# Neighbour-attention stage: the final 1x1 convolution and its copy-out spread over the tile loop of the next half-group

A Trainium2 kernel in raw Bass, reviewed for correctness before it was run.

## The reference

~~~python
import numpy as np
import jax
import jax.numpy as jnp
def _softmax(x, axis=-1):
    return jax.nn.softmax(x, axis=axis)
def _gelu(x):
    return jax.nn.gelu(x, approximate=True)
def _silu(x):
    return jax.nn.silu(x)
def _sigmoid(x):
    return jax.nn.sigmoid(x)
def _layernorm(x, axis=-1, eps=1e-05):
    m = jnp.mean(x, axis=axis, keepdims=True)
    v = jnp.var(x, axis=axis, keepdims=True)
    return (x - m) / jnp.sqrt(v + eps)
def _scatter_add(tgt, idx, src, axis=0):
    return tgt.at[idx].add(src)
def _segment_sum(src, seg, n):
    return jax.ops.segment_sum(src, seg, n)
kernel_name = 'mk_conv_preact_d2_conv_nchw64_r2_a839ab'
def setup_inputs(seed: int=0):
    np.random.seed(seed)
    _w = jnp.asarray
    def _rec_inputs():
        import jax
        import jax.numpy as jnp
        _gk = jax.random.key(seed)
        x = -0.0003957 + 1 * jax.random.normal(jax.random.fold_in(_gk, 1), (32, 32, 56, 56), jnp.float32)
        return x
    x = _rec_inputs()
    def _L0_conv_setup():
        import jax, jax.numpy as jnp
        import numpy as np
        K = 3
        STRIDE = 1
        PAD = 1
        C_IN = 32
        C_OUT = 32
        OUT_H = 56
        OUT_W = 56
        IN_DIM = C_IN * K * K
        POSITIONS = OUT_H * OUT_W
        BATCH = 32
        def _unfold(x, k, stride, padding):
            xp = jnp.pad(x, ((0, 0), (0, 0), (padding, padding), (padding, padding)))
            B, C, Hp, Wp = xp.shape
            oh = (Hp - k) // stride + 1
            ow = (Wp - k) // stride + 1
            tiles = [xp[:, :, i:i + stride * oh:stride, j:j + stride * ow:stride] for i in range(k) for j in range(k)]
            patches = jnp.stack(tiles, axis=2)
            return patches.reshape(B, C * k * k, oh * ow)
        key = jax.random.key(seed)
        kx, kw = jax.random.split(key)
        x = jax.random.normal(kx, (BATCH, C_IN, OUT_H, OUT_W), dtype=jnp.float32)
        std = float(np.sqrt(2.0 / IN_DIM))
        weight = jax.random.normal(kw, (C_OUT, POSITIONS, IN_DIM), dtype=jnp.float32) * std
        bias = jnp.zeros((C_OUT, POSITIONS), dtype=jnp.float32)
        return {'x': x, 'weight': weight, 'bias': bias}
    _L0_conv_all = _L0_conv_setup()
    _L0_conv_in = {k: v for k, v in _L0_conv_all.items() if k in ('weight', 'bias')}
    del _L0_conv_all
    def _L1_conv_setup():
        import jax, jax.numpy as jnp
        import numpy as np
        B, C, H, W, K, OUT = (8, 32, 56, 56, 16, 32)
        BN_EPS = 1e-05
        def _pairwise_distance(p):
            inner = -2.0 * jnp.einsum('bnc,bmc->bnm', p, p)
            sq = jnp.sum(p * p, axis=-1, keepdims=True)
            return sq + inner + jnp.swapaxes(sq, 1, 2)
        key = jax.random.key(seed)
        ks = jax.random.split(key, 5)
        return {'x': jax.random.normal(ks[0], (B, C, H, W), jnp.float32), 'W_emb': jax.random.normal(ks[1], (C, C), jnp.float32) * 0.05, 'b_emb': jnp.zeros((C,), jnp.float32), 'W_att': jax.random.normal(ks[2], (2 * C, 1), jnp.float32) * 0.05, 'b_att': jnp.zeros((1,), jnp.float32), 'W_conv': jax.random.normal(ks[3], (2 * C, OUT), jnp.float32) * 0.05, 'b_conv': jnp.zeros((OUT,), jnp.float32), 'gamma': jnp.ones((OUT,), jnp.float32), 'beta': jnp.zeros((OUT,), jnp.float32)}
    _L1_conv_all = _L1_conv_setup()
    _L1_conv_in = {k: v for k, v in _L1_conv_all.items() if k in ('W_emb', 'b_emb', 'W_att', 'b_att', 'W_conv', 'b_conv', 'gamma', 'beta')}
    del _L1_conv_all
    return {'x': x, 'L0_conv_weight': _L0_conv_in['weight'], 'L0_conv_bias': _L0_conv_in['bias'], 'L1_conv_W_emb': _L1_conv_in['W_emb'], 'L1_conv_b_emb': _L1_conv_in['b_emb'], 'L1_conv_W_att': _L1_conv_in['W_att'], 'L1_conv_b_att': _L1_conv_in['b_att'], 'L1_conv_W_conv': _L1_conv_in['W_conv'], 'L1_conv_b_conv': _L1_conv_in['b_conv'], 'L1_conv_gamma': _L1_conv_in['gamma'], 'L1_conv_beta': _L1_conv_in['beta']}
def reference(x, L0_conv_weight, L0_conv_bias, L1_conv_W_emb, L1_conv_b_emb, L1_conv_W_att, L1_conv_b_att, L1_conv_W_conv, L1_conv_b_conv, L1_conv_gamma, L1_conv_beta):
    import jax
    import jax.numpy as jnp
    def _L0_conv_ref(x, weight, bias):
        import jax, jax.numpy as jnp
        import numpy as np
        K = 3
        STRIDE = 1
        PAD = 1
        C_IN = 32
        C_OUT = 32
        OUT_H = 56
        OUT_W = 56
        IN_DIM = C_IN * K * K
        POSITIONS = OUT_H * OUT_W
        BATCH = 32
        def _unfold(x, k, stride, padding):
            xp = jnp.pad(x, ((0, 0), (0, 0), (padding, padding), (padding, padding)))
            B, C, Hp, Wp = xp.shape
            oh = (Hp - k) // stride + 1
            ow = (Wp - k) // stride + 1
            tiles = [xp[:, :, i:i + stride * oh:stride, j:j + stride * ow:stride] for i in range(k) for j in range(k)]
            patches = jnp.stack(tiles, axis=2)
            return patches.reshape(B, C * k * k, oh * ow)
        B = x.shape[0]
        patches = _unfold(x, K, STRIDE, PAD)
        patches = patches.transpose(0, 2, 1)
        out = jnp.einsum('bpi,opi->bop', patches, weight)
        out = out + bias[None, :, :]
        return out.reshape(B, C_OUT, OUT_H, OUT_W)
    def _L1_conv_ref(x, W_emb, b_emb, W_att, b_att, W_conv, b_conv, gamma, beta):
        import jax, jax.numpy as jnp
        import numpy as np
        B, C, H, W, K, OUT = (8, 32, 56, 56, 16, 32)
        BN_EPS = 1e-05
        def _pairwise_distance(p):
            inner = -2.0 * jnp.einsum('bnc,bmc->bnm', p, p)
            sq = jnp.sum(p * p, axis=-1, keepdims=True)
            return sq + inner + jnp.swapaxes(sq, 1, 2)
        b, c, h, w = x.shape
        n = h * w
        pts = x.reshape(b, c, n).transpose(0, 2, 1)
        p = jax.lax.stop_gradient(pts)
        p = p / jnp.maximum(jnp.linalg.norm(p, axis=1, keepdims=True), 1e-12)
        dist = _pairwise_distance(p)
        _, nn_idx = jax.lax.top_k(-dist, K)
        bidx = jnp.arange(b)[:, None, None]
        nbr = pts[bidx, nn_idx]
        e = pts @ W_emb + b_emb
        e_n = nbr @ W_emb + b_emb
        cat = jnp.concatenate([jnp.broadcast_to(e[:, :, None, :], e_n.shape), e_n], axis=-1)
        logits = jax.nn.leaky_relu(cat @ W_att + b_att, negative_slope=0.1)
        attn = jax.nn.softmax(logits, axis=2)
        agg = jnp.sum(nbr * attn, axis=2)
        hfeat = jnp.concatenate([pts, agg], axis=-1)
        y = hfeat @ W_conv + b_conv
        mu = jnp.mean(y, axis=(0, 1))
        var = jnp.var(y, axis=(0, 1))
        y = (y - mu) / jnp.sqrt(var + BN_EPS) * gamma + beta
        y = jax.nn.relu(y)
        y = y + pts
        return y.transpose(0, 2, 1).reshape(b, -1, h, w)
    def _gn(v, G=32, eps=1e-05):
        B_, C_, H_, W_ = v.shape
        g = v.reshape(B_, G, C_ // G, H_, W_)
        m = jnp.mean(g, axis=(2, 3, 4), keepdims=True)
        s = jnp.var(g, axis=(2, 3, 4), keepdims=True)
        return ((g - m) / jnp.sqrt(s + eps)).reshape(v.shape)
    def _ln_c(v, eps=1e-06):
        m = jnp.mean(v, axis=1, keepdims=True)
        s = jnp.var(v, axis=1, keepdims=True)
        return (v - m) / jnp.sqrt(s + eps)
    def _ln_t(v, eps=1e-05):
        m = jnp.mean(v, axis=-1, keepdims=True)
        s = jnp.var(v, axis=-1, keepdims=True)
        return (v - m) / jnp.sqrt(s + eps)
    def _to_tokens(v):
        B_, C_, H_, W_ = v.shape
        return v.reshape(B_, C_, H_ * W_).transpose(0, 2, 1)
    def _from_tokens(t, like):
        B_, C_, H_, W_ = like.shape
        return t.transpose(0, 2, 1).reshape(B_, C_, H_, W_)
    x = x + _L0_conv_ref(_gn(x), L0_conv_weight, L0_conv_bias)
    x = x + _L1_conv_ref(_gn(x), L1_conv_W_emb, L1_conv_b_emb, L1_conv_W_att, L1_conv_b_att, L1_conv_W_conv, L1_conv_b_conv, L1_conv_gamma, L1_conv_beta)
    return x
_drawn_inputs = setup_inputs
def setup_inputs(seed=0):
    import zlib
    import numpy as np
    out = dict(_drawn_inputs(seed))
    spreads = {'L0_conv_bias': (0.0, 0.1),
     'L1_conv_b_emb': (0.0, 0.8),
     'L1_conv_b_conv': (0.0, 0.8),
     'L1_conv_gamma': (1.0, 0.2),
     'L1_conv_beta': (0.0, 0.286)}
    factors = {'L1_conv_W_emb': 8.0, 'L1_conv_W_att': 8.0}
    for name, (base, spread) in spreads.items():
        noise = np.random.default_rng([zlib.crc32(name.encode()), seed]).standard_normal(out[name].shape)
        drawn = base * np.exp(spread * noise) if base else spread * noise
        out[name] = jnp.asarray(drawn.astype(out[name].dtype))
    for name, factor in factors.items():
        out[name] = (out[name] * factor).astype(out[name].dtype)
    return out
~~~

## The kernel before

This version passed the check below.

Parts that the change does not touch are left out, as marked.

~~~python
from contextlib import ExitStack
import concourse.bass as bass
from concourse import mybir
FP32 = mybir.dt.float32
U32 = mybir.dt.uint32
ALU = mybir.AluOpType
ACT = mybir.ActivationFunctionType
AX = mybir.AxisListType
BATCH, C, H, W = 32, 32, 56, 56
N = H * W
K = 3
IN_DIM = C * K * K
NEIGHBOURS = 16
P = 128
PER = P // C
GROUPS = BATCH // PER
HP, WP = H + 2, W + 2
EPS = 1e-5
CH = 448
NCH = N // CH
QN = N // PER
QH = H // PER
ROWLEN = C + 2
TCOLS = 112
TSTEP = N // TCOLS
# ... lines 26 to 28 left out
def normalise_input(nc, x, xg):
    x_rows = x.rearrange("b c h w -> (b c) (h w)")
    with ExitStack() as stack:
        enter = stack.enter_context
        x_in = enter(nc.sbuf_tensor("x_in", [P, 2, N], FP32))
        padded = enter(nc.sbuf_tensor("padded", [P, 2, H, WP], FP32))
        stats = enter(nc.sbuf_tensor("stats", [P, 2, NCH, 6], FP32))
        moments = enter(nc.sbuf_tensor("moments", [P, 2, 2], FP32))
        std = enter(nc.sbuf_tensor("std", [P, 2], FP32))
        scale = enter(nc.sbuf_tensor("scale", [P, 2], FP32))
        shift = enter(nc.sbuf_tensor("shift", [P, 2], FP32))
        eps = enter(nc.sbuf_tensor("eps", [P, 1], FP32))
        zero_row = enter(nc.sbuf_tensor("zero_row", [C, BATCH * WP], FP32))
        x_loaded0 = enter(nc.semaphore("n0_x_loaded0"))
        x_loaded1 = enter(nc.semaphore("n0_x_loaded1"))
        cleared = enter(nc.semaphore("n0_cleared"))
        chain = enter(nc.semaphore("n0_chain"))
        moments_ready = enter(nc.semaphore("n0_moments_ready"))
        std_ready = enter(nc.semaphore("n0_std_ready"))
        coef_ready = enter(nc.semaphore("n0_coef_ready"))
        normed = enter(nc.semaphore("n0_normed"))
        border_stored = enter(nc.semaphore("n0_border"))
        stored0 = enter(nc.semaphore("n0_stored0"))
        stored1 = enter(nc.semaphore("n0_stored1"))
# ... lines 53 to 112 left out
def convolve(nc, weight, xg, conv):
    SLOTS = 4
    CHUNKS = W // (2 * SLOTS)
    KC = K * C
    with ExitStack() as stack:
        enter = stack.enter_context
        windows = enter(nc.sbuf_tensor("windows", [KC, 2, PER, BATCH * WP], FP32))
        w_in = enter(nc.sbuf_tensor("w_in", [P, 2, SLOTS, IN_DIM], FP32))
        w_turned = enter(nc.sbuf_tensor("w_turned", [KC, 4, K * P], FP32))
        conv_sb = enter(nc.sbuf_tensor("conv_sb", [P, BATCH, QN], FP32))
        ident = enter(nc.sbuf_tensor("ident_c", [P, P], FP32))
        w_ps = enter(nc.psum_tensor("w_ps", [P, 2, 512], FP32))
        conv_ps = enter(nc.psum_tensor("conv_ps", [P, 2, SLOTS, P], FP32))
        ident_ready = enter(nc.semaphore("c_ident"))
        win0 = enter(nc.semaphore("c_win0"))
        win1 = enter(nc.semaphore("c_win1"))
        w0 = enter(nc.semaphore("c_w0"))
        w1 = enter(nc.semaphore("c_w1"))
        turned = enter(nc.semaphore("c_turned"))
        wt_ready = enter(nc.semaphore("c_wt_ready"))
        multiplied = enter(nc.semaphore("c_multiplied"))
        copied = enter(nc.semaphore("c_copied"))
        out_stored = enter(nc.semaphore("c_out"))
        passed = enter(nc.semaphore("c_passed"))
# ... lines 137 to 140 left out
        TURN_FREE, WT_FREE, MUL_FREE, COPY_FREE = 2 * SLOTS, 2, 2 * W, 2
# ... lines 142 to 227 left out
def prepare(nc, x, conv, bias, W_emb, W_att, feat, unit, base, half_sq, table):
    conv_rows, base_rows = conv.rearrange("b c n -> (b c) n"), base.rearrange("b c n -> (b c) n")
    x_rows = x.rearrange("b c h w -> (b c) (h w)")
    TBANK = 3
    TBANKS = -(-TSTEP // TBANK)
    TRING = 4
    TW = PER * ROWLEN
    STORES = 2 + 3 * PER
    with ExitStack() as stack:
        enter = stack.enter_context
        x1_sb = enter(nc.sbuf_tensor("x1_sb", [P, 2, N], FP32))
        x_sb = enter(nc.sbuf_tensor("x_sb", [P, 2, N], FP32))
        feat_sb = enter(nc.sbuf_tensor("feat_sb", [P, 2, N], FP32))
        unit_sb = enter(nc.sbuf_tensor("unit_sb", [P, 2, N], FP32))
        squares = enter(nc.sbuf_tensor("squares", [P, N], FP32))
        bias_sb = enter(nc.sbuf_tensor("bias_sb", [P, N], FP32))
        table_sb = enter(nc.sbuf_tensor("table_sb", [TCOLS, 2, PER, TSTEP, ROWLEN], FP32))
        half_sb = enter(nc.sbuf_tensor("half_sb", [PER, N], FP32))
        stats = enter(nc.sbuf_tensor("stats_p", [P, NCH, 6], FP32))
        small = enter(nc.sbuf_tensor("small", [P, 2, 8], FP32))
        eps = enter(nc.sbuf_tensor("eps_p", [P, 1], FP32))
        halves = enter(nc.sbuf_tensor("halves", [P, PER], FP32))
        to_table = enter(nc.sbuf_tensor("to_table", [P, PER, ROWLEN], FP32))
        w_emb_t = enter(nc.sbuf_tensor("w_emb_t", [C, PER, C], FP32))
        w_att = enter(nc.sbuf_tensor("w_att", [C, 2], FP32))
        half_ps = enter(nc.psum_tensor("half_ps", [P, 4, 512], FP32))
        table_ps = enter(nc.psum_tensor("table_ps", [P, TRING, 512], FP32))
        const_loaded = enter(nc.semaphore("p_const"))
        cleared = enter(nc.semaphore("p_cleared"))
        shares_made = enter(nc.semaphore("p_shares"))
        const_ready = enter(nc.semaphore("p_ready"))
        chain = enter(nc.semaphore("p_chain"))
        chain_act = enter(nc.semaphore("p_chain_act"))
        loaded0 = enter(nc.semaphore("p_loaded0"))
        loaded1 = enter(nc.semaphore("p_loaded1"))
        stored0 = enter(nc.semaphore("p_stored0"))
        stored1 = enter(nc.semaphore("p_stored1"))
        moments_ready = enter(nc.semaphore("p_moments"))
        std_ready = enter(nc.semaphore("p_std"))
        coef_ready = enter(nc.semaphore("p_coef"))
        feat_ready = enter(nc.semaphore("p_feat"))
        norm_ready = enter(nc.semaphore("p_norm"))
        rnorm_ready = enter(nc.semaphore("p_rnorm"))
        unit_ready = enter(nc.semaphore("p_unit"))
        squares_ready = enter(nc.semaphore("p_squares"))
        base_ready = enter(nc.semaphore("p_base"))
        half_made = enter(nc.semaphore("p_half_made"))
        half_ready = enter(nc.semaphore("p_half"))
        table_made = enter(nc.semaphore("p_table_made"))
        table_ready = enter(nc.semaphore("p_table"))
# ... lines 278 to 283 left out
        def _(sp):
# ... lines 285 to 292 left out
            with sp.Fori(0, GROUPS // 2) as i:
                for par in range(2):
                    g = i * 2 + par
                    sp.wait_ge(feat_ready, g + 1)
                    for b in range(PER):
                        sp.dma_start(feat[:, bass.ds((g * PER + b) * N, N)], feat_sb[C * b:C * (b + 1), par, :]).then_inc(stored[par], 16)
                    sp.wait_ge(base_ready, g + 1)
                    sp.dma_start(base_rows[bass.ds(g * P, P), :], x_sb[:, par, :]).then_inc(stored[par], 16)
                    sp.wait_ge(unit_ready, g + 1)
                    for b in range(PER):
                        sp.dma_start(unit[:, bass.ds((g * PER + b) * N, N)], unit_sb[C * b:C * (b + 1), par, :]).then_inc(stored[par], 16)
                    sp.wait_ge(table_ready, g * TBANKS + (TBANKS + 1))
                    for b in range(PER):
                        sp.dma_start(table[bass.ds((g * PER + b) * N, N), :].rearrange("(p k) c -> p (k c)", k=TSTEP),
                                       table_sb[:, par, b, :, :].rearrange("p k c -> p (k c)")).then_inc(stored[par], 16)
                    sp.wait_ge(half_ready, g * 2 + 3)
                    sp.dma_start(half_sq[bass.ds(g * PER * N, PER * N)].rearrange("(b n) -> b n", n=N), half_sb[:, :]).then_inc(stored[par], 16)
            for par in range(2):
                sp.wait_ge(stored[par], 16 * STORES * (GROUPS // 2 + 1))
        @block.vector
        def _(dve):
# ... lines 314 to 328 left out
            with dve.Fori(0, GROUPS // 2) as i:
                for par in range(2):
# ... lines 331 to 337 left out
                    for c in range(NCH):
                        nc.vector.bn_stats(stats[:, c, :], x1_g[:, c * CH:(c + 1) * CH]).then_inc(chain, 1)
                    dve.wait_ge(chain, 2 + NCH)
                    nc.vector.bn_aggr(small[:, par, mean:var + 1], stats[:].rearrange("p a b -> p (a b)")).then_inc(moments_ready, 1)
                    dve.wait_ge(std_ready, g + 1)
                    nc.vector.reciprocal(col(par, scale), col(par, std)).then_inc(chain, 1)
                    dve.wait_ge(chain, 3 + NCH)
                    nc.vector.scalar_tensor_tensor(col(par, shift), col(par, mean), -1.0, col(par, scale),
                                                   ALU.mult, ALU.mult).then_inc(coef_ready, 1)
                    dve.wait_ge(norm_ready, g + 1)
                    nc.vector.tensor_scalar_max(col(par, rnorm), col(par, norm), 1e-12).then_inc(chain, 1)
                    dve.wait_ge(chain, 4 + NCH)
                    nc.vector.reciprocal(col(par, rnorm), col(par, rnorm)).then_inc(rnorm_ready, 1)
                    for t in range(TBANKS):
# ... lines 352 to 359 left out
        def _(act):
            act.wait_ge(const_ready, 1)
            with act.Fori(0, GROUPS // 2) as i:
                for par in range(2):
# ... lines 364 to 367 left out
                    nc.scalar.activation(feat_sb[:, par, :], x1_sb[:, par, :], ACT.Identity, bias=col(par, shift),
                                         scale=col(par, scale)).then_inc(feat_ready, 1)
                    act.wait_ge(half_made, g * NCH + 1)
                    act.wait_ge(feat_ready, g + 1)
                    nc.scalar.activation(squares[:, :], feat_sb[:, par, :], ACT.Square,
# ... lines 373 to 384 left out
                    for c0, n in ((0, 4), (4, 3)):
                        act.wait_ge(half_made, g * NCH + (c0 + n + 1))
                        nc.scalar.activation(half_sb[:, c0 * CH:(c0 + n) * CH].rearrange("p (a b) -> p a b", b=CH),
                                             half_ps[0:PER, 0:n, 0:CH], ACT.Copy).then_inc(half_ready, 1)
                    act.sem_clear(chain_act)
        @block.tensor
        def _(pe):
            pe.wait_ge(const_loaded, 16 * (2 * PER + 2))
            nc.tensor.matmul(half_ps[:, 0, 0:2], w_emb_t[:].rearrange("k b c -> k (b c)"), w_att[:], start=True, stop=True).then_inc(shares_made, 1)
            pe.sem_inc(half_made, 1)
            pe.wait_ge(const_ready, 1)
            with pe.Fori(0, GROUPS // 2) as i:
                for par in range(2):
# ... lines 398 to 411 left out
                    for c in range(NCH):
                        pe.wait_ge(half_ready, g * 2 + (1 if c < 4 else 2))
                        nc.tensor.matmul(half_ps[0:PER, c % 4, 0:CH], halves[:], squares[:, c * CH:(c + 1) * CH],
                                         start=True, stop=True).then_inc(half_made, 1)
        @block.gpsimd
        def _(pool):
# ... lines 418 to 422 left out
            with pool.Fori(0, GROUPS // 2) as i:
                for par in range(2):
                    g = i * 2 + par
                    pool.wait_ge(stored[par], (i + 1) * (16 * STORES))
                    pool.dma_start(x1_sb[:, par, :], conv_rows[bass.ds(g * P, P), :]).then_inc(loaded[par], 16)
                    pool.dma_start(x_sb[:, par, :], x_rows[bass.ds(g * P, P), :]).then_inc(loaded[par], 16)
                    pool.wait_ge(feat_ready, g + 1)
                    nc.gpsimd.tensor_tensor(x_sb[:, par, :], x1_sb[:, par, :], feat_sb[:, par, :], ALU.add).then_inc(base_ready, 1)
TILES = PER * N // P
HALF_TILES = TILES // 2
TAIL = N % P
FULL = N // P
ROW_LAG = 1
ATT_LAG = 3
EXP_LAG = 4
TURN_LAG = 4
PEEL = 4
def each_tile(engine, body, between):
    def start(g, half):
        for k in range(half * HALF_TILES, half * HALF_TILES + PEEL):
            body(g, k, k % 2, k // 2, 2 * half)
        between(g, half)
    def others(g, half):
        first, b = half * HALF_TILES, 2 * half
        for k0, count, batch in ((first + PEEL, FULL - PEEL, b), (first + FULL, 1, None), (first + FULL + 1, FULL, b + 1)):
            if batch is None:
                body(g, k0, k0 % 2, k0 // 2, (b, b + 1))
                continue
            with engine.Fori(0, count // 2) as i:
                for u in range(2):
                    k = k0 + u
                    body(g, i * 2 + k, k % 2, i + k // 2, batch)
    def rest(g):
        others(g, 0)
        start(g, 1)
        others(g, 1)
    start(0, 0)
    with engine.Fori(0, GROUPS - 1) as g:
        rest(g)
        start(g + 1, 0)
    rest(GROUPS - 1)
def begun(g, k, lag):
    return not (isinstance(g, int) and isinstance(k, int) and g * TILES + k < lag)
def earlier(k, lag):
    return k - lag + TILES if isinstance(k, int) and k < lag else k - lag
def attend(nc, feat, unit, half_sq, table, W_emb, b_emb, W_att, b_att, W_conv, b_conv, y):
    BANK = 512
    BANKS = [(c, min(BANK, N - c)) for c in range(0, N, BANK)]
    NB = len(BANKS)
    LAST = NB * BANK
    KD = C + 2
    F0 = 64
    LOADS = 4
    COLS = PER * N
    H8 = NEIGHBOURS // 2
    PART = 224
    PARTS = N // PART
    PASSED = NEIGHBOURS
    FLAG = LAST + BANK - 1
    NEVER = -3.0e38
    ALL = GROUPS * TILES
    OWN_LAG = 2
    with ExitStack() as stack:
        enter = stack.enter_context
        queries = enter(nc.sbuf_tensor("queries", [KD, 2, P], FP32))
        points = enter(nc.sbuf_tensor("points", [KD, COLS], FP32))
        hidden = enter(nc.sbuf_tensor("hidden", [F0 + C, COLS], FP32))
        scores = enter(nc.sbuf_tensor("scores", [P, 2, N], FP32))
        found = enter(nc.sbuf_tensor("found", [P, PARTS, H8], FP32))
        rest = enter(nc.sbuf_tensor("rest", [P, PARTS * H8], FP32))
        best = enter(nc.sbuf_tensor("best", [P, NEIGHBOURS + 1], FP32))
        doubt = enter(nc.sbuf_tensor("doubt", [P, 2], FP32))
        ones = enter(nc.sbuf_tensor("ones", [P, 1], FP32))
        doubts = enter(nc.sbuf_tensor("doubts", [1, 1], U32))
        place = enter(nc.sbuf_tensor("place", [P, NEIGHBOURS], U32))
        placed = enter(nc.sbuf_tensor("placed", [P, NEIGHBOURS], FP32))
        swap = enter(nc.sbuf_tensor("swap", [P, NEIGHBOURS], FP32))
        own_place = enter(nc.sbuf_tensor("own_place", [P, TILES], FP32))
        own_number = enter(nc.sbuf_tensor("own_number", [P, TILES], U32))
        row = enter(nc.sbuf_tensor("row", [P, 2, NEIGHBOURS], U32))
        batch_row = enter(nc.sbuf_tensor("batch_row", [P, TILES], FP32))
        near = enter(nc.sbuf_tensor("near", [P, 2, NEIGHBOURS, ROWLEN], FP32))
        own = enter(nc.sbuf_tensor("own", [P, TILES, ROWLEN], FP32))
        logit = enter(nc.sbuf_tensor("logit", [P, 2, 2, NEIGHBOURS], FP32))
        top = enter(nc.sbuf_tensor("top", [P, 1], FP32))
        expd = enter(nc.sbuf_tensor("expd", [P, 2, NEIGHBOURS], FP32))
        total = enter(nc.sbuf_tensor("total", [P, 2], FP32))
        inverse = enter(nc.sbuf_tensor("inverse", [P, 1], FP32))
        attn = enter(nc.sbuf_tensor("attn", [P, NEIGHBOURS], FP32))
        weighted = enter(nc.sbuf_tensor("weighted", [P, NEIGHBOURS, C], FP32))
        summed = enter(nc.sbuf_tensor("summed", [P, 2, C], FP32))
        y_sb = enter(nc.sbuf_tensor("y_sb", [C, 2, N], FP32))
        ident = enter(nc.sbuf_tensor("ident_a", [P, P], FP32))
        emb_bias = enter(nc.sbuf_tensor("emb_bias", [C + 1, 1], FP32))
        spread = enter(nc.sbuf_tensor("spread", [C + 1, P], FP32))
        att_own = enter(nc.sbuf_tensor("att_own", [C + 1, 1], FP32))
        att_other = enter(nc.sbuf_tensor("att_other", [C + 1, 1], FP32))
        att_bias = enter(nc.sbuf_tensor("att_bias", [P, 1], FP32))
        to_y = enter(nc.sbuf_tensor("to_y", [F0 + C, C], FP32))
        ps = enter(nc.psum_tensor("psum", [P, 8 * BANK], FP32))
        cleared = enter(nc.semaphore("a_cleared"))
        const_loaded = enter(nc.semaphore("a_const"))
        spread_ready = enter(nc.semaphore("a_spread"))
        bias_made = enter(nc.semaphore("a_bias"))
        const_ready = enter(nc.semaphore("a_ready"))
        ident_ready = enter(nc.semaphore("a_ident"))
        half0_loaded = enter(nc.semaphore("a_half0"))
        half1_loaded = enter(nc.semaphore("a_half1"))
        scored = enter(nc.semaphore("a_scored"))
        scores_in = enter(nc.semaphore("a_scores_in"))
        staged0 = enter(nc.semaphore("a_staged0"))
        staged1 = enter(nc.semaphore("a_staged1"))
        scores_free = enter(nc.semaphore("a_scores_free"))
        doubt_ready = enter(nc.semaphore("a_doubt"))
        doubts_made = enter(nc.semaphore("a_doubts_made"))
        doubts_in = enter(nc.semaphore("a_doubts_in"))
        own_in = enter(nc.semaphore("a_own_in"))
        numbered = enter(nc.semaphore("a_numbered"))
        rows_ready = enter(nc.semaphore("a_rows_ready"))
        near_free = enter(nc.semaphore("a_near_free"))
        pool_passed = enter(nc.semaphore("a_pool_passed"))
        pe_passed = enter(nc.semaphore("a_pe_passed"))
        dve_passed = enter(nc.semaphore("a_dve_passed"))
        near0a = enter(nc.semaphore("a_near0a"))
        near0b = enter(nc.semaphore("a_near0b"))
        near1a = enter(nc.semaphore("a_near1a"))
        near1b = enter(nc.semaphore("a_near1b"))
        logits_ready = enter(nc.semaphore("a_logits"))
        exp_ready = enter(nc.semaphore("a_exp"))
        summed_ready = enter(nc.semaphore("a_summed"))
        sums_turned = enter(nc.semaphore("a_turned"))
        sums_in = enter(nc.semaphore("a_sums_in"))
        y_made = enter(nc.semaphore("a_y_made"))
        y_in = enter(nc.semaphore("a_y_in"))
        y_stored0 = enter(nc.semaphore("a_y_stored0"))
        y_stored1 = enter(nc.semaphore("a_y_stored1"))
        chain = enter(nc.semaphore("a_chain"))
# ... lines 560 to 562 left out
        STAGE_FREE, SCORES_FREE, BANKS_FREE, NEAR_FREE, SUMMED_FREE, SUMS_FREE, Y_FREE = 2 * NB, 2, NB, 2, 2, 4, 1
        YG = PER * NCH
        half_sq_row = half_sq.rearrange("(o n) -> o n", o=1)
        @block.sync
        def _(sp):
            sp.wait_ge(cleared, 9)
            with nc.allow_non_contiguous_dma(reason="a few small weights"):
# ... lines 570 to 572 left out
                sp.dma_start(att_other[0:C, :], W_att[C:2 * C, :]).then_inc(const_loaded, 16)
                sp.dma_start(to_y[0:C, :], W_conv[0:C, :]).then_inc(const_loaded, 16)
                sp.dma_start(to_y[C:C + 1, :], b_conv.rearrange("(o k) -> o k", o=1)).then_inc(const_loaded, 16)
                sp.dma_start(to_y[F0:F0 + C, :], W_conv[C:2 * C, :]).then_inc(const_loaded, 16)
            def load_half(g, half):
                sp.wait_ge(y_made, g * YG + (half + 1) * (YG // 2))
                cols = slice(half * 2 * N, (half + 1) * 2 * N)
                at = bass.ds(g * COLS + half * 2 * N, 2 * N)
                sp.dma_start(points[0:C, cols], unit[:, at]).then_inc(half_loaded[half], 16)
                sp.dma_start(hidden[0:C, cols], feat[:, at]).then_inc(half_loaded[half], 16)
                sp.dma_start(points[C:C + 1, cols], half_sq_row[:, at]).then_inc(half_loaded[half], 16)
                with nc.allow_non_contiguous_dma(reason="a table row for each partition"):
                    sp.dma_start(own[:, half * HALF_TILES:(half + 1) * HALF_TILES, :],
                                 table[at, :].rearrange("(k p) c -> p k c", p=P)).then_inc(half_loaded[half], 16)
            def body(g, k, par, pair, batch):
                tile = g * TILES + k
                sp.wait_ge(scored, tile * NB + (STAGE_FREE - NB))
                sp.dma_start(queries[0:C, par, :], unit[:, bass.ds(tile * P, P)]).then_inc(staged[par], 16)
                sp.dma_start(queries[C + 1:C + 2, par, :], half_sq_row[:, bass.ds(tile * P, P)]).then_inc(staged[par], 16)
            def between(g, half):
                if half == 0:
                    load_half(g, 1)
# ... lines 595 to 599 left out
        def _(pool):
            nc.gpsimd.iota(own_number[:], [[P, TILES]], base=0, channel_multiplier=1).then_inc(numbered, 1)
            pool.wait_ge(cleared, 9)
            nc.gpsimd.affine_select(out=ident[:], in_=ident[:], compare_op=ALU.not_equal, fill=1.0, base=0,
                                    pattern=[[-1, P]], channel_multiplier=1).then_inc(ident_ready, 1)
            with pool.Fori(0, GROUPS * TILES // 2) as i:
                for par in range(2):
# ... lines 607 to 609 left out
                    for j in range(1, NEIGHBOURS):
                        pool.indirect_dma_start(near[:, par, j, :], None, table[:, :],
                                                bass.IndirectOffsetOnAxis(ap=row[:, par, j:j + 1], axis=0)).then_inc(near_in[par][j // H8], 16)
        @block.tensor
        def _(pe):
# ... lines 615 to 618 left out
            nc.tensor.matmul(ps[:, 0:1], spread[:], att_own[:], start=True, stop=False)
            nc.tensor.matmul(ps[:, 0:1], spread[:], att_other[:], start=False, stop=True).then_inc(bias_made, 1)
            pe.wait_ge(const_ready, 1)
            pe.wait_ge(ident_ready, 1)
# ... lines 623 to 629 left out
            def turn(tile, par):
                pe.wait_ge(summed_ready, tile + 1)
                pe.wait_ge(sums_in, tile + SUMS_FREE)
                nc.tensor.transpose(ps[0:C, LAST:LAST + P], summed[:, par, :], ident[:]).then_inc(sums_turned, 1)
            def convolve_1x1(g, half):
                pe.wait_ge(sums_in, g * TILES + ((half + 1) * HALF_TILES + SUMS_FREE))
                for c in range(2 * NCH):
                    at = half * 2 * N + c * CH
                    pe.wait_ge(y_in, g * YG + (half * (YG // 2) + c + Y_FREE))
                    nc.tensor.matmul(ps[0:C, LAST:LAST + CH], to_y[:], hidden[:, at:at + CH],
                                     start=True, stop=True).then_inc(y_made, 1)
                gate(pe, y_in, g * YG + ((half + 1) * (YG // 2) + Y_FREE), pe_passed)
            def body(g, k, par, pair, batch):
                tile = g * TILES + k
                if isinstance(k, int) and k in (0, HALF_TILES):
                    gate(pe, half_loaded[k // HALF_TILES], g * (16 * LOADS) + 16 * LOADS, pe_passed)
                pe.wait_ge(staged[par], (g * (TILES // 2) + pair) * 32 + 32)
                parts = [(0, P, batch)] if isinstance(batch, int) else [(0, TAIL, batch[0]), (TAIL, P - TAIL, batch[1])]
                for c, (at, width) in enumerate(BANKS):
                    gate(pe, scores_in, tile * NB + (c + 1), pe_passed)
                    for r0, rows, b in parts:
                        last = nc.tensor.matmul(ps[r0:r0 + rows, at:at + width], queries[:, par, r0:r0 + rows],
                                                points[:, b * N + at:b * N + at + width], start=True, stop=True)
                    last.then_inc(scored, 1)
                if begun(g, k, 1):
                    add_doubts(tile - 1)
                if begun(g, k, TURN_LAG):
                    turn(tile - TURN_LAG, (par + TURN_LAG) % 2)
            def between(g, half):
                if half:
                    convolve_1x1(g, 0)
                elif not isinstance(g, int):
                    convolve_1x1(g - 1, 1)
            each_tile(pe, body, between)
            add_doubts(ALL - 1)
            for tile in range(ALL - TURN_LAG, ALL):
                turn(tile, tile % 2)
            convolve_1x1(GROUPS - 1, 1)
        @block.scalar
        def _(act):
            act.sem_inc(scores_in, BANKS_FREE)
# ... lines 671 to 674 left out
            act.wait_ge(bias_made, 1)
            nc.scalar.activation(att_bias[:], ps[:, 0:1], ACT.Copy).then_inc(const_ready, 1)
            def copy_doubts(tile):
                act.wait_ge(doubts_made, tile + 1)
                nc.scalar.activation(doubts[:], ps[0:1, FLAG:FLAG + 1], ACT.Copy).then_inc(doubts_in, 1)
            def copy_own(tile, k, par):
                act.wait_ge(near_free, tile + 1)
                nc.scalar.activation(near[:, par, 0:1, :], own[:, bass.ds(k, 1), :], ACT.Copy).then_inc(own_in, 1)
            def exponentiate(tile, par):
                act.wait_ge(logits_ready, tile + 1)
                nc.scalar.activation(expd[:, par, :], logit[:, par, 1, :], ACT.Exp,
                                     accum_out=total[:, par:par + 1]).then_inc(exp_ready, 1)
            def finish(tile, k):
                act.wait_ge(sums_turned, tile + (1 + SUMMED_FREE))
                nc.scalar.activation(hidden[F0:F0 + C, bass.ds(k * P, P)], ps[0:C, LAST:LAST + P],
                                     ACT.Copy).then_inc(sums_in, 1)
            def store_y(g, half):
                for b in range(2):
                    act.wait_ge(y_stored[b], g * 32 + (half + 1) * 16)
                    for c in range(NCH):
                        made = half * (YG // 2) + b * NCH + c + 1
                        act.wait_ge(y_made, g * YG + (made + YG))
                        nc.scalar.activation(y_sb[:, b, c * CH:(c + 1) * CH], ps[0:C, LAST:LAST + CH], ACT.Copy).then_inc(y_in, 1)
                    act.wait_ge(y_in, g * YG + (made + Y_FREE))
                    act.dma_start(y[bass.ds(g * PER + (2 * half + b), 1), :, :].rearrange("o c n -> (o c) n"),
                                  y_sb[:, b, :]).then_inc(y_stored[b], 16)
            def body(g, k, par, pair, batch):
                tile = g * TILES + k
                if begun(g, k, EXP_LAG):
                    exponentiate(tile - EXP_LAG, (par + EXP_LAG) % 2)
                act.wait_ge(scores_free, tile + (SCORES_FREE - 1))
                for c, (at, width) in enumerate(BANKS):
                    act.wait_ge(scored, tile * NB + (c + 1 + STAGE_FREE))
                    nc.scalar.activation(scores[:, par, at:at + width], ps[:, at:at + width], ACT.Copy).then_inc(scores_in, 1)
                if begun(g, k, 1):
                    copy_doubts(tile - 1)
                if begun(g, k, TURN_LAG):
                    finish(tile - TURN_LAG, earlier(k, TURN_LAG))
                if begun(g, k, OWN_LAG):
                    copy_own(tile - OWN_LAG, earlier(k, OWN_LAG), par)
            def between(g, half):
                if half:
                    store_y(g, 0)
                elif not isinstance(g, int):
# ... lines 719 to 724 left out
                finish(ALL - lag, TILES - lag)
                if lag > OWN_LAG:
                    copy_own(ALL - (lag - OWN_LAG), TILES - (lag - OWN_LAG), lag % 2)
            store_y(GROUPS - 1, 1)
            for b in range(2):
                act.wait_ge(y_stored[b], 16 + 32 * GROUPS)
        @block.vector
        def _(dve):
# ... lines 733 to 740 left out
            nc.vector.memset(points[C:C + 2, :], -1.0).then_inc(cleared, 1)
            nc.vector.memset(hidden[C:F0, :], 1.0).then_inc(cleared, 1)
            dve.wait_ge(const_loaded, 16 * 7)
            dve.wait_ge(chain, 1)
            nc.vector.tensor_scalar(spread[:], spread[:], emb_bias[:, 0:1], None, ALU.mult).then_inc(spread_ready, 1)
            dve.sem_clear(chain)
            for k0, k1, rows, b in ((0, FULL + 1, slice(0, P), 0), (FULL, FULL + 1, slice(TAIL, P), 1),
                                    (FULL + 1, HALF_TILES, slice(0, P), 1)):
                for half in range(2):
                    at = half * HALF_TILES
                    if rows.start:
                        dve.wait_ge(chain, 2)
                    nc.vector.memset(batch_row[rows, at + k0:at + k1], float((2 * half + b) * N)).then_inc(chain, 1)
            dve.wait_ge(numbered, 1)
            dve.wait_ge(chain, 6)
# ... lines 756 to 759 left out
            steps = [0]
            def step(instruction):
                instruction.then_inc(chain, 1)
                steps[0] += 1
                return steps[0]
            def clear_chain():
                dve.wait_ge(chain, steps[0])
                dve.sem_clear(chain)
                steps[0] = 0
# ... lines 769 to 777 left out
            def rows_out(n, k, par):
                dve.wait_ge(chain, n)
                nc.vector.scalar_tensor_tensor(row[:, par, :], placed[:], batch_row[:, bass.ds(k, 1)], swap[:],
                                               ALU.add, ALU.add).then_inc(rows_ready, 1)
            def await_near(par, pair):
                for part, count in zip(near_in[par], (H8 - 1, H8)):
                    gate(dve, part, pair * (16 * count) + 16 * count, dve_passed)
# ... lines 785 to 811 left out
                dve.sem_inc(near_free, 1)
                dve.wait_ge(sums_turned, tile + (SUMMED_FREE - 1))
                nc.vector.tensor_reduce(summed[:, par, :], weighted[:].rearrange("p k c -> p c k"), AX.X, ALU.add).then_inc(summed_ready, 1)
            def body(g, k, par, pair, batch):
                tile = g * TILES + k
                rows_due, attention_due = begun(g, k, ROW_LAG), begun(g, k, ATT_LAG)
                row_k, att_k, other = earlier(k, ROW_LAG), earlier(k, ATT_LAG), 1 - par
# ... lines 819 to 835 left out
                if attention_due:
                    await_near(other, g * (TILES // 2) + pair - 2 + par)
                if rows_due:
                    rows_out(n, row_k, other)
# ... lines 840 to 885 left out
                steps[0] += 3
                dve.wait_ge(chain, steps[0])
                dve.sem_inc(scores_free, 1)
                clear_chain()
                if isinstance(k, int) and k == 0 and not isinstance(g, int):
                    dve.wait_ge(rows_ready, g * TILES)
                    step(nc.vector.tensor_scalar(batch_row[:], batch_row[:], float(PER * N), None, ALU.add))
                    clear_chain()
# ... lines 894 to 903 left out
def normalise_output(nc, y, base, gamma, beta, out):
# ... lines 905 to 907 left out
    with ExitStack() as stack:
        enter = stack.enter_context
        y_all = enter(nc.sbuf_tensor("y_all", [P, GROUPS, N], FP32))
        base_sb = enter(nc.sbuf_tensor("base_sb", [P, 4, N], FP32))
        stats = enter(nc.sbuf_tensor("stats_o", [P, GROUPS * NCH, 6], FP32))
        moments = enter(nc.sbuf_tensor("moments_o", [P, 2], FP32))
        small = enter(nc.sbuf_tensor("small_o", [P, 8], FP32))
        affine = enter(nc.sbuf_tensor("affine", [P, 2], FP32))
        average = enter(nc.sbuf_tensor("average", [P, P], FP32))
        average_ps = enter(nc.psum_tensor("average_ps", [P, 2], FP32))
        cleared = enter(nc.semaphore("o_cleared"))
        const_loaded = enter(nc.semaphore("o_const"))
        average_ready = enter(nc.semaphore("o_average"))
        chain = enter(nc.semaphore("o_chain"))
        averaged = enter(nc.semaphore("o_averaged"))
        std_ready = enter(nc.semaphore("o_std"))
        coef_ready = enter(nc.semaphore("o_coef"))
        relu_ready = enter(nc.semaphore("o_relu"))
        added = enter(nc.semaphore("o_added"))
        y_loaded = [enter(nc.semaphore(f"o_y{g}")) for g in range(GROUPS)]
        base_loaded = [enter(nc.semaphore(f"o_b{g}")) for g in range(GROUPS)]
        stored = [enter(nc.semaphore(f"o_s{g}")) for g in range(GROUPS)]
# ... lines 930 to 957 left out
        def _(dve):
            steps = [0]
            def link(instruction):
                steps[0] += 1
                instruction.then_inc(chain, 1)
                dve.wait_ge(chain, steps[0])
            link(nc.vector.memset(col(eps), EPS))
            for g in range(GROUPS):
                dve.wait_ge(y_loaded[g], 16)
                for c in range(NCH):
                    nc.vector.bn_stats(stats[:, g * NCH + c, :], y_all[:, g, c * CH:(c + 1) * CH]).then_inc(chain, 1)
                    steps[0] += 1
            dve.wait_ge(chain, steps[0])
# ... lines 971 to 1006 left out
def build(nc, x, weight, bias, W_emb, b_emb, W_att, b_att, W_conv, b_conv, gamma, beta, out):
    xg = nc.dram_tensor("xg", [C, HP, BATCH, WP], FP32).ap()
    conv, base, y = (nc.dram_tensor(name, [BATCH, C, N], FP32).ap() for name in ("conv", "base", "y"))
    feat, unit = (nc.dram_tensor(name, [C, BATCH * N], FP32).ap() for name in ("feat", "unit"))
    half_sq = nc.dram_tensor("half_sq", [BATCH * N], FP32).ap()
    table = nc.dram_tensor("table", [BATCH * N, ROWLEN], FP32).ap()
# ... lines 1013 to 1017 left out
_INS = ["x", "L0_conv_weight", "L0_conv_bias", "L1_conv_W_emb", "L1_conv_b_emb", "L1_conv_W_att", "L1_conv_b_att",
        "L1_conv_W_conv", "L1_conv_b_conv", "L1_conv_gamma", "L1_conv_beta"]
_OUTS = [((BATCH, C, H, W), "float32")]
def kernel(**inputs):
# ... lines 1022 to 1027 left out
    for name in _INS:
        a = _np.ascontiguousarray(inputs[name])
        arrays[f"in_{name}_dram"] = a
        args.append(nc.dram_tensor(f"in_{name}_dram", a.shape, _mybir.dt.from_np(a.dtype), kind="ExternalInput").ap())
    for i, (shape, dtype) in enumerate(_OUTS):
        dt = _mybir.dt.from_np(_np.dtype(dtype))
        args.append(nc.dram_tensor(f"out_{i}_dram", shape, dt, kind="ExternalOutput").ap())
# ... lines 1035 to 1038 left out
~~~

## The change

The old code ran the fourteen 1x1 convolution chunks of a half-group as one burst between tiles, and the score pipeline stood still meanwhile. The new code issues one chunk per tile in the first `Y_STEPS` looped tiles of the following half. TensorE multiplies a chunk right after the tile's transpose, and ScalarE copies it into `y_sb` at the end of the same tile. `each_tile` is rearranged so that `between` (loads and stores) runs after those fourteen tiles. The chunks of the very last half are done after the loop.

~~~diff
--- before.py
+++ after.py
@@ -436,32 +436,39 @@
 ATT_LAG = 3
 EXP_LAG = 4
 TURN_LAG = 4
 PEEL = 4
+Y_STEPS = 2 * NCH
 def each_tile(engine, body, between):
     def start(g, half):
         for k in range(half * HALF_TILES, half * HALF_TILES + PEEL):
-            body(g, k, k % 2, k // 2, 2 * half)
-        between(g, half)
+            body(g, k, k % 2, k // 2, 2 * half, None)
+    def run(g, k0, count, batch, y_half, steps):
+        with engine.Fori(0, count // 2) as i:
+            for u in range(2):
+                k = k0 + u
+                step = None if y_half is None else y_half + ((i * 2 + u) if steps else Y_STEPS,)
+                body(g, i * 2 + k, k % 2, i + k // 2, batch, step)
     def others(g, half):
         first, b = half * HALF_TILES, 2 * half
-        for k0, count, batch in ((first + PEEL, FULL - PEEL, b), (first + FULL, 1, None), (first + FULL + 1, FULL, b + 1)):
-            if batch is None:
-                body(g, k0, k0 % 2, k0 // 2, (b, b + 1))
-                continue
-            with engine.Fori(0, count // 2) as i:
-                for u in range(2):
-                    k = k0 + u
-                    body(g, i * 2 + k, k % 2, i + k // 2, batch)
-    def rest(g):
-        others(g, 0)
+        if half:
+            y_half = (g, 0)
+        else:
+            y_half = None if isinstance(g, int) else (g - 1, 1)
+        run(g, first + PEEL, Y_STEPS, b, y_half, True)
+        between(g, half)
+        run(g, first + PEEL + Y_STEPS, FULL - PEEL - Y_STEPS, b, y_half, False)
+        body(g, first + FULL, (first + FULL) % 2, (first + FULL) // 2, (b, b + 1), None)
+        run(g, first + FULL + 1, FULL, b + 1, None, False)
+    start(0, 0)
+    others(0, 0)
+    with engine.Fori(0, GROUPS - 1) as g:
         start(g, 1)
         others(g, 1)
-    start(0, 0)
-    with engine.Fori(0, GROUPS - 1) as g:
-        rest(g)
         start(g + 1, 0)
-    rest(GROUPS - 1)
+        others(g + 1, 0)
+    start(GROUPS - 1, 1)
+    others(GROUPS - 1, 1)
 def begun(g, k, lag):
     return not (isinstance(g, int) and isinstance(k, int) and g * TILES + k < lag)
 def earlier(k, lag):
     return k - lag + TILES if isinstance(k, int) and k < lag else k - lag
@@ -510,9 +517,9 @@
         inverse = enter(nc.sbuf_tensor("inverse", [P, 1], FP32))
         attn = enter(nc.sbuf_tensor("attn", [P, NEIGHBOURS], FP32))
         weighted = enter(nc.sbuf_tensor("weighted", [P, NEIGHBOURS, C], FP32))
         summed = enter(nc.sbuf_tensor("summed", [P, 2, C], FP32))
-        y_sb = enter(nc.sbuf_tensor("y_sb", [C, 2, N], FP32))
+        y_sb = enter(nc.sbuf_tensor("y_sb", [C, 2 * N], FP32))
         ident = enter(nc.sbuf_tensor("ident_a", [P, P], FP32))
         emb_bias = enter(nc.sbuf_tensor("emb_bias", [C + 1, 1], FP32))
         spread = enter(nc.sbuf_tensor("spread", [C + 1, P], FP32))
         att_own = enter(nc.sbuf_tensor("att_own", [C + 1, 1], FP32))
@@ -583,9 +590,9 @@
                 sp.dma_start(points[C:C + 1, cols], half_sq_row[:, at]).then_inc(half_loaded[half], 16)
                 with nc.allow_non_contiguous_dma(reason="a table row for each partition"):
                     sp.dma_start(own[:, half * HALF_TILES:(half + 1) * HALF_TILES, :],
                                  table[at, :].rearrange("(k p) c -> p k c", p=P)).then_inc(half_loaded[half], 16)
-            def body(g, k, par, pair, batch):
+            def body(g, k, par, pair, batch, y_step):
                 tile = g * TILES + k
                 sp.wait_ge(scored, tile * NB + (STAGE_FREE - NB))
                 sp.dma_start(queries[0:C, par, :], unit[:, bass.ds(tile * P, P)]).then_inc(staged[par], 16)
                 sp.dma_start(queries[C + 1:C + 2, par, :], half_sq_row[:, bass.ds(tile * P, P)]).then_inc(staged[par], 16)
@@ -630,17 +637,12 @@
             def turn(tile, par):
                 pe.wait_ge(summed_ready, tile + 1)
                 pe.wait_ge(sums_in, tile + SUMS_FREE)
                 nc.tensor.transpose(ps[0:C, LAST:LAST + P], summed[:, par, :], ident[:]).then_inc(sums_turned, 1)
-            def convolve_1x1(g, half):
-                pe.wait_ge(sums_in, g * TILES + ((half + 1) * HALF_TILES + SUMS_FREE))
-                for c in range(2 * NCH):
-                    at = half * 2 * N + c * CH
-                    pe.wait_ge(y_in, g * YG + (half * (YG // 2) + c + Y_FREE))
-                    nc.tensor.matmul(ps[0:C, LAST:LAST + CH], to_y[:], hidden[:, at:at + CH],
-                                     start=True, stop=True).then_inc(y_made, 1)
-                gate(pe, y_in, g * YG + ((half + 1) * (YG // 2) + Y_FREE), pe_passed)
-            def body(g, k, par, pair, batch):
+            def convolve_1x1(g, half, c):
+                at = c * CH + half * 2 * N
+                nc.tensor.matmul(ps[0:C, LAST:LAST + CH], to_y[:], hidden[:, bass.ds(at, CH)], start=True, stop=True).then_inc(y_made, 1)
+            def body(g, k, par, pair, batch, y_step):
                 tile = g * TILES + k
                 if isinstance(k, int) and k in (0, HALF_TILES):
                     gate(pe, half_loaded[k // HALF_TILES], g * (16 * LOADS) + 16 * LOADS, pe_passed)
                 pe.wait_ge(staged[par], (g * (TILES // 2) + pair) * 32 + 32)
@@ -650,22 +652,26 @@
                     for r0, rows, b in parts:
                         last = nc.tensor.matmul(ps[r0:r0 + rows, at:at + width], queries[:, par, r0:r0 + rows],
                                                 points[:, b * N + at:b * N + at + width], start=True, stop=True)
                     last.then_inc(scored, 1)
+                if y_step is not None:
+                    y_g, y_half, c = y_step
+                    gate(pe, y_in, y_g * YG + c + (y_half * Y_STEPS + Y_FREE), pe_passed)
                 if begun(g, k, 1):
                     add_doubts(tile - 1)
                 if begun(g, k, TURN_LAG):
                     turn(tile - TURN_LAG, (par + TURN_LAG) % 2)
-            def between(g, half):
-                if half:
-                    convolve_1x1(g, 0)
-                elif not isinstance(g, int):
-                    convolve_1x1(g - 1, 1)
-            each_tile(pe, body, between)
+                if y_step is not None and not isinstance(c, int):
+                    gate(pe, sums_in, tile + (SUMS_FREE - TURN_LAG + 1), pe_passed)
+                    convolve_1x1(y_g, y_half, c)
+            each_tile(pe, body, lambda g, half: None)
             add_doubts(ALL - 1)
             for tile in range(ALL - TURN_LAG, ALL):
                 turn(tile, tile % 2)
-            convolve_1x1(GROUPS - 1, 1)
+            pe.wait_ge(sums_in, ALL + SUMS_FREE)
+            for c in range(Y_STEPS):
+                pe.wait_ge(y_in, (GROUPS - 1) * YG + Y_STEPS + c + Y_FREE)
+                convolve_1x1(GROUPS - 1, 1, c)
         @block.scalar
         def _(act):
             act.sem_inc(scores_in, BANKS_FREE)
             act.sem_inc(sums_in, SUMS_FREE)
@@ -687,19 +693,19 @@
             def finish(tile, k):
                 act.wait_ge(sums_turned, tile + (1 + SUMMED_FREE))
                 nc.scalar.activation(hidden[F0:F0 + C, bass.ds(k * P, P)], ps[0:C, LAST:LAST + P],
                                      ACT.Copy).then_inc(sums_in, 1)
+            def copy_y(g, half, c):
+                for b in range(2):
+                    act.wait_ge(y_stored[b], g * 32 + (half + 1) * 16)
+                act.wait_ge(y_made, g * YG + c + (half * Y_STEPS + 1 + YG))
+                nc.scalar.activation(y_sb[:, bass.ds(c * CH, CH)], ps[0:C, LAST:LAST + CH], ACT.Copy).then_inc(y_in, 1)
             def store_y(g, half):
                 for b in range(2):
-                    act.wait_ge(y_stored[b], g * 32 + (half + 1) * 16)
-                    for c in range(NCH):
-                        made = half * (YG // 2) + b * NCH + c + 1
-                        act.wait_ge(y_made, g * YG + (made + YG))
-                        nc.scalar.activation(y_sb[:, b, c * CH:(c + 1) * CH], ps[0:C, LAST:LAST + CH], ACT.Copy).then_inc(y_in, 1)
-                    act.wait_ge(y_in, g * YG + (made + Y_FREE))
+                    act.wait_ge(y_in, g * YG + ((half + 1) * Y_STEPS + Y_FREE))
                     act.dma_start(y[bass.ds(g * PER + (2 * half + b), 1), :, :].rearrange("o c n -> (o c) n"),
-                                  y_sb[:, b, :]).then_inc(y_stored[b], 16)
-            def body(g, k, par, pair, batch):
+                                  y_sb[:, b * N:(b + 1) * N]).then_inc(y_stored[b], 16)
+            def body(g, k, par, pair, batch, y_step):
                 tile = g * TILES + k
                 if begun(g, k, EXP_LAG):
                     exponentiate(tile - EXP_LAG, (par + EXP_LAG) % 2)
                 act.wait_ge(scores_free, tile + (SCORES_FREE - 1))
@@ -711,8 +717,10 @@
                 if begun(g, k, TURN_LAG):
                     finish(tile - TURN_LAG, earlier(k, TURN_LAG))
                 if begun(g, k, OWN_LAG):
                     copy_own(tile - OWN_LAG, earlier(k, OWN_LAG), par)
+                if y_step is not None and not isinstance(y_step[2], int):
+                    copy_y(*y_step)
             def between(g, half):
                 if half:
                     store_y(g, 0)
                 elif not isinstance(g, int):
@@ -724,8 +732,10 @@
                     copy_doubts(ALL - 1)
                 finish(ALL - lag, TILES - lag)
                 if lag > OWN_LAG:
                     copy_own(ALL - (lag - OWN_LAG), TILES - (lag - OWN_LAG), lag % 2)
+            for c in range(Y_STEPS):
+                copy_y(GROUPS - 1, 1, c)
             store_y(GROUPS - 1, 1)
             for b in range(2):
                 act.wait_ge(y_stored[b], 16 + 32 * GROUPS)
         @block.vector
@@ -811,9 +821,9 @@
                 dve.wait_ge(chain, n)
                 dve.sem_inc(near_free, 1)
                 dve.wait_ge(sums_turned, tile + (SUMMED_FREE - 1))
                 nc.vector.tensor_reduce(summed[:, par, :], weighted[:].rearrange("p k c -> p c k"), AX.X, ALU.add).then_inc(summed_ready, 1)
-            def body(g, k, par, pair, batch):
+            def body(g, k, par, pair, batch, y_step):
                 tile = g * TILES + k
                 rows_due, attention_due = begun(g, k, ROW_LAG), begun(g, k, ATT_LAG)
                 row_k, att_k, other = earlier(k, ROW_LAG), earlier(k, ATT_LAG), 1 - par
                 att_tile = tile - ATT_LAG
~~~

## The check

The check is the build for the chip, then a run in the instruction-level simulator with its race detector on. The run must end, and the outputs must be finite and agree with the reference within bounds. The ways it can end:

A. it passes
B. a data race: two accesses to the same memory (SBUF, PSUM or DRAM) that nothing orders, a PSUM bank conflict among them
C. a semaphore race: a wait that different increments can meet, or an increment or clear that is not ordered with a wait and can change what the wait sees
D. deadlock or hang: instructions wait on each other for ever, whether the build finds the cycle, the simulator stops, or the run times out
E. NaN or inf turns up in an output or on the way
F. wrong values: finite, but they differ from the reference by more than the check allows
G. a read of memory that was never written or still holds another tile's data, or an access out of bounds
H. the build refuses the kernel: no space, an operand or instruction that the hardware rules do not allow, or a check of the builder such as low-precision accumulation
I. the chip stops the program with an error

## The review, before the run

Numbers used: `TILES` = 98, `HALF_TILES` = 49, `FULL` = 24, `PEEL` = 4, `Y_STEPS` = 14, `YG` = 28, `NB` = 7. Bank 7 (`LAST`) holds the transposes, the convolution chunk and the `FLAG` column.

**Tile coverage.** Each half runs 4 + 14 + 6 + 1 + 24 = 49 tiles. The order is (0,0), then for g = 0..6 (g,1) and (g+1,0), then (7,1), so every half occurs once. Parity and pair still follow `k % 2` and `i + k // 2`; half 1 starts its runs at 53, 67 and 74. `others(0, 0)` now sees an integer g, but k is at least 4 there, so `begun` stays true.

**Chunk counts.** (g,0) is convolved in (g,1). (g,1) is convolved in (g+1,0), and (7,1) in the epilogue. That gives 16 × 14 = 224 increments of `y_made`, as before. `copy_y` waits for `g * YG + c + (half * Y_STEPS + 1 + YG)`, which is exactly this chunk above the initial 28.

**Bank 7, the place that deserves the least trust.** In a step, TensorE does the scores, then `gate(pe, y_in, ...)`, `add_doubts(tile - 1)`, `turn(tile - 4)`, a gate on `sums_in` and the chunk.
- The first gate requires chunk c-1 to be copied before anything else writes bank 7.
- The second gate is `tile + 1`. With four initial credits it means that `finish(tile - 4)` has read the transpose. ScalarE runs `copy_doubts(tile - 1)` before that `finish`, so its `FLAG` read is past too.
- After chunk 13, the next tile carries the integer step 14. It gates on all copies and issues no chunk, so tile 18 or 67 cannot overwrite the last one.
- The chunk covers 448 columns and `FLAG` is column 511. Every chunk is a complete start/stop group, so no accumulation is left open.
- How `add_doubts` and `turn` avoid each other's readers is partly hidden, but that order is unchanged.

**`hidden`.** The first chunk of (g,0) runs at k = 53 after `finish` of 49, while the half ended at 48. The first chunk of (g,1) runs at k = 4 of the next group after its `finish` of 0. Later `finish` writes go to the other half, and follow a `turn` that TensorE issues after the chunk. The largest slice ends at 6272 + 13·448 + 448 = 12544 = `COLS`.

**Reloads.** `load_half` waits for all 14 chunks of the data that it replaces. It now sits after tile 17 or 66, where the last chunk is issued. Queries for that tile are already staged, so sync does not block TensorE. By then scoring, `copy_own` and attention for the replaced half are finished. The data is needed only at tile 49 or 98.

**`y_sb`.** `copy_y` waits on both `y_stored` semaphores at `g * 32 + (half + 1) * 16`, where 16 is the initial credit. The previous store must therefore have landed. `store_y` waits for all 14 copies before either DMA. Each semaphore has one store in flight. The final 16 + 256 matches 16 stores.

**Deadlock.** The new TensorE wait needs `finish(tile - 4)`, which needs only this tile's scores, `add_doubts` and `turn`, all earlier in TensorE order. `copy_y` needs the chunk behind that `finish`. It delays the next `exponentiate` and adds no new demand on VectorE, because `copy_doubts` and `finish` already waited for the same VectorE results. `copy_own(tile - 2)` needs attention of tile - 4, whose exponential is already done.

**Python details.** `c` from the bank loop is replaced by the step's `c` before use, and the `y_step is not None` test guards the other case. The one-element tuple parses as intended. All four `body` functions take the new argument.

**Build.** A run-time offset for a TensorE moving operand and a few more registers are the remaining unknowns. ScalarE already uses the same `bass.ds` form. SBUF size is unchanged, and so is the arithmetic.

Chances: A 87%, B 4%, C 2%, D 3%, E 0.5%, F 1%, G 0.5%, H 2%, I 0%.
Forecast: A

## The result

The version passed the check.

## Why

The check passed. The change moves fourteen chunks from a burst into fourteen looped tiles, and each risk named below is closed by a wait with the right count or by the order of instructions on one engine.

**Bank 7 before a chunk.** TensorE runs `gate(pe, sums_in, tile + (SUMS_FREE - TURN_LAG + 1), pe_passed)` and then `convolve_1x1`. The threshold is tile + 1. With four initial credits, `sums_in` stands at 4 + (tile - 4) + 1 = tile + 1 once `finish(tile - TURN_LAG, ...)` is done, so the transpose has been read out. ScalarE issues `copy_doubts(tile - 1)` before that `finish`. A threshold of `tile` would have let the chunk overwrite a transpose still being copied.

**Bank 7 after a chunk.** The next tile runs `gate(pe, y_in, y_g * YG + c + (y_half * Y_STEPS + Y_FREE), pe_passed)` before `add_doubts` and `turn`. For chunk c this asks for the one initial credit plus every copy up to chunk c - 1. The last chunk has no following chunk to guard it. For it, `run` passes the integer `Y_STEPS`, so tiles 18 and 67 wait for all fourteen copies, while `not isinstance(c, int)` stops them from issuing a fifteenth chunk. Passing `None` there would have removed this wait between the last chunk's reader and the next writers of the bank; whether another chain would still order them cannot be settled from the printed parts.

**Order on ScalarE.** `copy_y(*y_step)` stands after `finish` in the body. TensorE's chunk waits for that same `finish`. Had `copy_y` stood first, ScalarE would have waited on `y_made` for a chunk whose gate needs a `finish` later in ScalarE's own order, which is a deadlock.

**Place of `between`.** It now follows the fourteen-tile run. `store_y` waits for `y_in` to reach `g * YG + ((half + 1) * Y_STEPS + Y_FREE)`, and the copies counted there are all earlier in ScalarE's order. `load_half` waits for `y_made` chunks from TensorE tiles whose queries sync has already staged. Left in `start`, `store_y` would have waited for copies behind it. The calls that reach `between` are of the same kinds as before: an integer g only for (0, 0) and (7, 1).

**Data ranges.** A chunk of (g, 0) reads columns below 2N = 6272 = 49 · 128, while the concurrent `finish` writes columns from 6272 up; for (g, 1) the sides swap. In the tiles, the first chunk of a half comes after `finish` of tile 49 or 0, one past the last tile of that half; the chunks of the very last half wait for `ALL + SUMS_FREE`, which is every `finish`.

**`y_sb`.** `copy_y` waits for both `y_stored` semaphores at `g * 32 + (half + 1) * 16`, so the previous half's two stores have landed before any column is rewritten. The total is 16 stores per semaphore, 256 plus the initial 16.

**Not settled.** No variant with one of these waits removed was run, so the named slips are deductions from code. The body of `gate`, `add_doubts` and parts of ScalarE's `between` are left out above; that they do what their names and uses suggest rests on the version before passing. Whether the score pipeline really stalls less is not run.

## On a chip

A simulator pass does not show that spreading the chunks saves time; nothing shown measures it. The moving operand now starts at a run-time offset, and the Trainium skill's page "SBUF — State Buffer" says that a start address held in a register is not checked for alignment by the ISA assert or the compiler back end. By the code, the offset moves in steps of 448 fp32 elements, so it stays a multiple of the element size.

## The review in hindsight

The forecast was right. The step that decided it was treating bank 7 from both sides: the `sums_in` gate of tile + 1 before a chunk, and the `y_in` gate in the next tile after it. In particular the review followed the last chunk: "the next tile carries the integer step 14. It gates on all copies and issues no chunk". That is the one chunk of a half which no later chunk's gate covers.

The deadlock argument was also closed by order: the TensorE wait needs a `finish` whose inputs from TensorE are scores, doubts and a transpose issued earlier.

There is one small gap. The review says that `store_y` waits for all 14 copies, but places only the reload after tile 17 or 66. It does not say that ScalarE's `store_y` also moved behind its own copies, though the same moved call to `between` in `others` settles both. It also does not list which calls to `between` carry an integer g, on which the `elif not isinstance(g, int)` branch depends.

## What to carry to other kernels

When a burst is spread over loop trips, check the last piece separately, since the wait that each next piece supplies for the one before is missing there. Check also that every store or reload that waits for the whole set stands, in its own engine's order, behind everything that the last piece still needs from that engine. Where a PSUM bank is shared by several producers, count the wait before each new write against the reader of the previous content, with the initial credits included. The Trainium skill's page "PSUM — Partial Sum Buffer" asks for guarding by bank and quadrant, so disjoint columns in one bank are not enough.
